# A change to a kernel

A Trainium2 kernel in raw Bass. Each change is traced through the code before it is run; then its result is given, and at the end why.

## The inputs

From the reference program:

~~~python
kernel_name = 'mk_metaformer_d2_conv_nhwc768_r2_d189d4'
~~~

The reference program's inputs, by name, type and shape:

~~~text
x: float32 [1, 32, 32, 384]
L0_conv_qkv_w: float32 [384, 1152]
L0_conv_qkv_b: float32 [1152]
L0_conv_proj_w: float32 [384, 384]
L0_conv_proj_b: float32 [384]
L0_conv_rel_pos_h: float32 [63, 32]
L0_conv_rel_pos_w: float32 [63, 32]
L0_ffn_Wr: float32 [384, 8]
L0_ffn_br: float32 [8]
L0_ffn_Wgu: float32 [8, 384, 768]
L0_ffn_bgu: float32 [8, 768]
L0_ffn_Wd: float32 [8, 384, 384]
L0_ffn_bd: float32 [8, 384]
L1_conv_w_qkv: float32 [640, 384]
L1_conv_w_out: float32 [384, 384]
L1_ffn_Wg_s: float32 [1, 384, 768]
L1_ffn_Wu_s: float32 [1, 384, 768]
L1_ffn_Wd_s: float32 [1, 768, 384]
L1_ffn_Wg_r: float32 [8, 384, 768]
L1_ffn_Wu_r: float32 [8, 384, 768]
L1_ffn_Wd_r: float32 [8, 768, 384]
L1_ffn_W_router: float32 [384, 8]
L1_ffn_expert_bias: float32 [8]
~~~

## The kernel

This version passes the check below. Parts that the changes do not touch are left out, as marked.

~~~python
from contextlib import ExitStack
import concourse.bass as bass
from concourse import mybir
F32 = mybir.dt.float32
F32R = mybir.dt.float32r
I32 = mybir.dt.int32
U32 = mybir.dt.uint32
ACT = mybir.ActivationFunctionType
ALU = mybir.AluOpType
AX = mybir.AxisListType
P = 128
GRID = 32
T = GRID * GRID
NT = T // P
C = 384
KC = C // P
D = 32
G = P // D
QK_SCALE = D ** -0.5
REL_SCALE = D ** 0.5
BANK = 512
HALF = T // BANK
WIN = 7
MASKED = -float(2 ** 100)
E = 8
# ... lines 26 to 31 left out
        self.eng, self.sem, self.n, self.off = eng, sem, 0, None
    def value(self):
        return self.n if self.off is None else self.off + self.n
    def wait(self, ins):
        self.n += 1
        ins.then_inc(self.sem, 1)
        self.eng.wait_ge(self.sem, self.value())
    def enter(self, turn, per_turn):
        self.first, self.per = self.n, per_turn
# ... lines 41 to 47 left out
        self.layer, self.I, self.slots = layer, inner, slots
        self.IC = inner // P
        self.blocks = ROUTED_BLOCKS
        self.blocks_before = layer * ROUTED_BLOCKS
def build(nc, x, qkv_w, qk_b, v_b, proj_w, proj_b, rel_both, Wr0, br0, Wgu0, bgu0, Wd0, bd0,
          w_qkv1, w_out1, Wg_s, Wu_s, Wd_s, Wg_r, Wu_r, Wd_r, Wr1, br1, out):
    ctx = ExitStack()
    base = [nc.sbuf_base + (-nc.sbuf_base) % 64]
# ... lines 56 to 65 left out
    with ctx:
        def sem(name):
            return ctx.enter_context(nc.semaphore(name))
        X = sb("X", [P, NT, C])
        lane = base[0]
        Xn = sb("Xn", [P, NT, C])
        expS = nc.alloc_sbuf_tensor_at("expS", [P, 4, 2 * BANK], F32, offset=lane)
        k_part0 = nc.alloc_sbuf_tensor_at("k_part0", [P, 2, 2, T], F32R, offset=lane)
        base[0] = lane + 4 * 4 * 2 * BANK
        XnT = sb("XnT", [P, KC, T])
        ident = sb("ident", [P, P])
        before = sb("before", [P, P])
        ones = sb("ones", [P, P])
        stats = sb("stats", [P, NT, 6])
        mv = sb("mv", [P, NT, 2])
        var_eps = sb("var_eps", [P, NT])
        std = sb("std", [P, NT])
        rstd = sb("rstd", [P, NT])
        router_w = sb("router_w", [P, 2, KC, E])
        router_b = sb("router_b", [P, 2])
        mask_const = nc.alloc_sbuf_tensor_at("mask_const", [P, T], F32, offset=base[0])
        logits_t = sb("logits_t", [P, T])
# ... lines 88 to 91 left out
        logits = sb("logits", [P, NT, E])
        top8 = sb("top8", [P, NT, 8])
        top8i = sb("top8i", [P, NT, 8], U32)
# ... lines 95 to 122 left out
        nmax = sb("nmax", [P, KC, G * NT])
        nmax_part = sb("nmax_part", [P, 2, G, NT // HALF])
        attT = XnT
        arena = base[0]
        STACK = 4 * G * T
# ... lines 128 to 135 left out
        PARTS = 4 * KC * 6 * T
        QA = [[at("QA00", [P, G, T], PARTS, F32R), at("QA01", [P, G, T], 0, F32R)]]
        KS = [[at("KS00", [P, G, T], PARTS + STACK, F32R), at("KS01", [P, G, T], STACK, F32R)]]
        QB = [[at("QB00", [P, G, T], PARTS + 2 * STACK, F32R), at("QB01", [P, G, T], 2 * STACK, F32R)]]
# ... lines 140 to 143 left out
        Wproj = [at("Wproj0", [P, KC, C], PARTS + 3 * STACK)]
# ... lines 145 to 180 left out
        base[0] = shared_base
# ... lines 182 to 186 left out
        PS = ctx.enter_context(nc.psum_tensor("PS", [P, 8, BANK], F32))
# ... lines 188 to 195 left out
        const_in = sem("const_in")
# ... lines 197 to 202 left out
        wproj_in = sem("wproj_in")
        x_biased = sem("x_biased")
# ... lines 205 to 211 left out
        var_ready = sem("var_ready")
        std_ready = sem("std_ready")
        xn_ready = sem("xn_ready")
        xT_psum = sem("xT_psum")
        xT_act = sem("xT_act")
        xT_dve = sem("xT_dve")
# ... lines 218 to 220 left out
        parts_stored = sem("parts_stored")
        k_stored = sem("k_stored")
        a_in = [sem("a_in0"), sem("a_in1")]
        b_in = [sem("b_in0"), sem("b_in1")]
# ... lines 225 to 228 left out
        max_done = sem("max_done")
# ... lines 230 to 235 stand in the diff
        added_dve = sem("added_dve")
        added_pool = sem("added_pool")
        sums_psum = sem("sums_psum")
        weighted_copied = sem("weighted_copied")
        sums_copied = sem("sums_copied")
        inverted = sem("inverted")
        normalised = sem("normalised")
        proj_psum = sem("proj_psum")
        proj_dve = sem("proj_dve")
        xs_zeroed = sem("xs_zeroed")
        zero_ready = sem("zero_ready")
        logits_psum = sem("logits_psum")
        logits_act = sem("logits_act")
        route_psum = sem("route_psum")
# ... lines 250 to 261 left out
        shared_psum = sem("shared_psum")
# ... lines 263 to 284 left out
        B_DMAS = [[16, 4, 4], [5, 5, 4]]
        W_LOAD = [16 * 4, 16 * 3]
        W_BEFORE = [0, E * W_LOAD[0]]
        PARTS_STORED = KC - 1
        K_DMAS = 2 * G
        def placed(dmas, layer, c):
            return 16 * sum(dmas[la][ch] for la in range(2) for ch in range(KC)
                            if (la, ch) <= (layer, c) and ch % 2 == c % 2)
# ... lines 293 to 304 left out
        EARLY_JOBS = [KC, KC + 1]
# ... lines 306 to 326 left out
        def rel_views(kind, lo, a, bank):
            src = PS[:, bank, 0:4 * KC * GRID].rearrange("p (r c n) -> p c r n", r=4, c=KC)
# ... lines 329 to 331 left out
        U = [len(units(0)), len(units(1))]
        PV_BEFORE = [0, KC * U[0]]
        TILES = G * NT // HALF
        BLOCKS = KC * HALF
        def pieces(hb):
            return TILES * HALF if 0 < hb < BLOCKS else TILES
# ... lines 338 to 344 stand in the diff
            return (0, T) if layer == 0 else (max(qt - 1, 0) * P, min(qt + 2, NT) * P)
        def pieces_at(hb, v):
            n, count = TILE_UNITS[hb // BLOCKS], pieces(hb)
            return range(count * v // n, count * (v + 1) // n) if v < n else range(0)
        def exp_tile(layer, c, u):
            n = (U[0] * c + u) % 3 if layer == 0 else u % 2
            return expS2[:, :, :] if n == 2 else expS[:, 2 * n:2 * n + 2, :]
# ... lines 352 to 363 stand in the diff
            return hb // HALF % KC, j // (NT // HALF), hb % HALF * (NT // HALF) + j % (NT // HALF)
        def piece_place(hb, i):
            if hb % BLOCKS == 0:
# ... lines 367 to 534 left out
        def _(pool):
# ... lines 536 to 583 left out
            for layer in range(2):
                if layer == 0:
                    pool.wait_ge(bias_in, 16 * 2)
                    pool.wait_ge(xn_ready, NT)
                    pool.tensor_tensor(X[:, :, :], X[:, :, :],
                                       p_bias[:, :].rearrange("p (a c) -> p a c", a=1).broadcast_to([P, NT, C]),
                                       ALU.add).then_inc(x_biased, 1)
                    for t in range(NT):
                        pool.wait_ge(v_copied, t + 1)
                        pool.tensor_tensor(V[:, t, :], V[:, t, :], v_bias[:, :], ALU.add).then_inc(v_biased, 1)
                if layer:
                    pool.wait_ge(job_dve, job_number(1, "k", 0))
                    for dst, src in ((KS[1][0][0:D], k_part(1, 0, False)), (KS[1][0][3 * D:P], k_part(1, 0, True))):
                        for g in range(G):
                            pool.dma_start(dst[:, g, :].bitcast(F32), src[D * g:D * g + D].bitcast(F32)).then_inc(k_in[1], 16)
# ... lines 599 to 605 stand in the diff
                        pool.wait_ge(sums_psum, hb - 1)
                    if v > 1:
                        pool.wait_ge(added_pool, adds_through(hb, v) - 1)
                    for pair in range(2):
# ... lines 610 to 612 left out
                        heads = slice(g0 % 2 * BANK, 2 * BANK)
                        acc = exp_acc[:, hb % 2, g0:2 * pair + 2, :].rearrange("p g n -> p (g n)")
                        pool.wait_ge(exp_done, 2 * (PER_HALF * hb + v) + pair + 1)
                        older = exp_tile(0, c, u - 1)[:, pair, heads] if v == 1 else acc
                        last = pool.tensor_tensor(acc, older, exp_tile(0, c, u)[:, pair, heads], ALU.add)
                    last.then_inc(added_pool, 1)
                def normalise(hb, cuts):
                    n = BANK // cuts
                    sums, weighted = norm_buffers(hb)
                    pool.wait_ge(weighted_copied, hb + 1)
                    for i in range(cuts):
                        pool.wait_ge(inverted, normalised_before(hb) + i + 1)
                        at_half = hb % HALF * BANK + i * n
                        pool.tensor_tensor(attT[:, hb // HALF % KC, at_half:at_half + n], weighted[:, i * n:(i + 1) * n],
                                           sums[:, i * n:(i + 1) * n], ALU.mult).then_inc(normalised, 1)
                for hb in range(BLOCKS * layer, BLOCKS * (layer + 1)):
# ... lines 629 to 635 stand in the diff
                pool.wait_ge(sums_psum, BLOCKS * (layer + 1))
                def load_weights(gate_up, down, dst_gu, dst_d, done):
                    for n, src in enumerate(gate_up):
                        width = 2 * m.I // len(gate_up)
                        pool.dma_start(dst_gu[:, :, n * width:(n + 1) * width],
                                       src.rearrange("(k p) n -> p k n", p=P)).then_inc(done, 16)
                    pool.dma_start(dst_d, down.rearrange("(k p) n -> p k n", p=P)).then_inc(done, 16)
                def expert(e, slot):
# ... lines 644 to 646 left out
                    if layer == 0:
                        pool.dma_start(bgu[:, slot, :], bgu0[bass.ds(e, 1)].rearrange("a n -> (a n)").partition_broadcast(P)).then_inc(w_in, 16)
# ... lines 649 to 655 stand in the diff
                    expert(q, q)
                if layer:
                    for f in range(m.IC):
# ... lines 659 to 664 left out
                for k in range(TOP):
                    for t in range(NT):
                        pool.indirect_dma_start(
                            xs[:, :], bass.IndirectOffsetOnAxis(ap=row_i[:, k, t:t + 1], axis=0),
# ... lines 669 to 675 stand in the diff
                    done = pool.value_load(end_i[layer][0:1, bass.ds(q, 1)], min_val=1, max_val=m.blocks)
                    pool.wait_ge(w_in, (q * W_LOAD[layer] + W_BEFORE[layer]))
                    pool.wait_ge(y_dve, done + m.blocks_before)
                    expert(q, q % m.slots)
                for par in range(2):
                    pool.wait_ge(y_stored[par], 16 * (layer + 1) * ((m.blocks + 1 - par) // 2))
                for t in range(NT):
                    if t >= 4 or layer:
                        pool.wait_ge(added, NT * layer + max(t - 3, 0))
                    for k in range(TOP):
                        pool.indirect_dma_start(
                            got[:, t % 4, k, :], None, ys[:, :],
# ... lines 688 to 709 stand in the diff
                if layer == 0:
                    act.wait_ge(qk_bias_in, 16)
                for n, (kind, a, b) in enumerate(jobs(layer)):
                    act.wait_ge(job_psum, JOBS[0] * layer + n + 1)
                    bank = job_bank(layer, n)
                    cols = slice(b * BANK, (b + 1) * BANK)
                    if kind == "q":
# ... lines 717 to 720 left out
                        else:
                            act.activation(q_part(1, a, False)[:, cols], PS[:, bank, :], ACT.Copy).then_inc(hi_act, 1)
                        continue
                    if kind == "k":
# ... lines 725 to 729 left out
                        else:
                            act.activation(k_part(1, a, False)[:, cols], PS[:, bank, :], ACT.Copy).then_inc(hi_act, 1)
                        continue
# ... lines 733 to 745 stand in the diff
                def unit_exp(c, unit, lo, hi, pair):
                    act.wait_ge(score_psum, unit * 2 + (2 * base + c * (2 * U[layer]) + pair + 1))
                    number = c * U[layer] + unit
                    if pair == 0 and layer:
                        act.wait_ge(pv_done, base + number - 1)
# ... lines 751 to 757 stand in the diff
                    act.activation(exp_tile(layer, c, unit)[:, pair, :].rearrange("p (b n) -> p b n", b=2)[:, :, lo:hi],
                                   PS[:, 2 * pair:2 * pair + 2, lo:hi], ACT.Exp, scale=QK_SCALE).then_inc(exp_done, 1)
# ... lines 760 to 763 left out
                def buffers_free(hb):
                    kept = 2 if layer == 0 else 1
                    if hb >= kept:
                        act.wait_ge(normalised, normalised_before(hb - kept + 1))
                def copy_weighted(hb):
                    c, half = hb // HALF % KC, hb % HALF
                    act.wait_ge(pv_done, base + U[layer] * c + U[layer] // 2 * (half + 1))
# ... lines 771 to 782 stand in the diff
                for c in range(KC):
                    for unit, (half, kt, lo, hi) in enumerate(units(layer)):
                        v = unit % per_half
# ... lines 786 to 799 stand in the diff
                def round_weights(chunks):
# ... lines 801 to 805 left out
                for half in range(HALF):
                    cols = slice(half * BANK, (half + 1) * BANK)
                    if layer:
                        if half:
                            act.wait_ge(xT_dve, 2 * (2 * layer + 2))
                        for kc in range(KC):
# ... lines 812 to 818 stand in the diff
                act.wait_ge(gap_ready, layer + 1)
                act.activation(weight[:, 1, :], gap[:, :], ACT.Exp).then_inc(exp_gap, 1)
                if layer:
                    round_weights(range(3, m.IC))
                o = m.blocks_before
                if layer:
                    for n in range(HALF * m.IC):
                        act.wait_ge(shared_psum, n + 1)
# ... lines 827 to 862 left out
                all_blocks(act, step)
# ... lines 864 to 885 stand in the diff
                if t % (NT // 2) == NT // 2 - 1:
                    st.wait(last)
            for layer in range(2):
# ... lines 889 to 896 left out
                for n, (kind, a, b) in enumerate(jobs(layer)):
                    bank = job_bank(layer, n)
                    cols = slice(b * BANK, (b + 1) * BANK)
# ... lines 900 to 911 left out
                def maxima(hb, some):
                    for i in some:
# ... lines 914 to 917 left out
                        if hb == 0:
                            src, dst = PS[:, bank:bank + 2, :], nmax[:, c, NT * g + qt:NT * g + qt + 1]
                        elif layer == 0:
                            src, dst = PS[:, bank, :], nmax_part[:, i % HALF, g, qt % (NT // HALF):qt % (NT // HALF) + 1]
                        else:
                            src, dst = PS[:, bank, 0:hi - lo], nmax[:, c, NT * g + qt:NT * g + qt + 1]
                        dve.tensor_reduce(dst, src, axis=AX.XY if hb == 0 else AX.X,
                                          op=ALU.max, negate=True).then_inc(max_done, 1)
                def merge(hb):
                    c, half = hb // HALF % KC, hb % HALF
                    dst = nmax[:, c, :].rearrange("p (g h n) -> p g h n", g=G, h=HALF)[:, :, half, :]
# ... lines 929 to 975 stand in the diff
                        cols = slice(half * BANK, (half + 1) * BANK)
                        for kc in range(KC):
                            dve.wait_ge(xn_hi_ready, KC * half + kc + 1)
# ... lines 979 to 991 stand in the diff
                for k in range(TOP):
                    last = dve.tensor_tensor(chosen[:, k],
                                             iota_e[:, :].rearrange("p (a e) -> p a e", a=1).broadcast_to([P, NT, E]),
                                             top_f[:, :, k:k + 1].broadcast_to([P, NT, E]), ALU.is_equal)
                st.wait(last)
                dve.tensor_tensor(picked[:, :, :], chosen[:, 0], chosen[:, 1], ALU.add).then_inc(picked_ready, 1)
                dve.wait_ge(exp_gap, layer + 1)
                st.wait(dve.tensor_scalar(weight[:, 0, :], weight[:, 1, :], 1.0, None, ALU.add))
                st.wait(dve.reciprocal(weight[:, 0, :], weight[:, 0, :]))
# ... lines 1001 to 1005 left out
                for r, shift in enumerate((1, 2, 4)):
                    src, dst = tile_cum[r], tile_cum[r + 1]
# ... lines 1008 to 1119 left out
        def _(pe):
            pe.wait_ge(ident_ready, 1)
            def run_jobs(layer, first, end):
                pe.wait_ge(wq_in[layer], 16)
                for n, (kind, a, b) in list(enumerate(jobs(layer)))[first:end]:
                    bank = job_bank(layer, n)
                    if layer == 0 and n >= LATE_JOBS + 2:
                        evacuated(pe, layer, n - 2)
                    elif n >= 8:
                        evacuated(pe, layer, n - 8)
                    if kind in ("q", "k"):
                        if layer == 0 and kind == "k" and (a, b) == (0, 0):
                            pe.wait_ge(wk_in, 16)
                        col = (0 if kind == "q" else C) + a * P
                        for kc in range(KC):
                            last = pe.matmul(PS[:, bank, :], Wqkv[layer][:, kc, col:col + P], XnT[:, kc, b * BANK:(b + 1) * BANK],
                                             start=kc == 0, stop=kc == KC - 1)
                    else:
                        if a == 0 and kind == "relh":
                            evacuated(pe, layer, HALF * KC - 1)
                            pe.wait_ge(rel_ready, 1)
                        for r in range(4):
                            i = 4 * a + r
                            rhs = (q32[:, :, i * GRID:(i + 1) * GRID] if kind == "relh" else
                                   q32[:, :, :].rearrange("p c (h w) -> p c h w", w=GRID)[:, :, :, i])
                            table = rel_diff[:, i] if kind == "relh" else relw_bd[:, i:i + GRID, :]
                            last = pe.matmul(PS[:, bank, r * KC * GRID:(r + 1) * KC * GRID].rearrange("p (c n) -> p c n", c=KC),
                                             table.rearrange("p j g -> p (j g)"), rhs, start=r == 0, stop=r == 3, skip_group_check=True)
# ... lines 1148 to 1173 stand in the diff
                v_col, v_width = (2 * C, C) if layer == 0 else (C + P, P)
                njobs = len(jobs(layer))
# ... lines 1176 to 1186 left out
                def max_piece(hb, i):
# ... lines 1188 to 1192 left out
                    if hb % BLOCKS == 0:
                        if i >= 3:
# ... lines 1195 to 1201 stand in the diff
                        last = pe.matmul(PS[:, bank + (k - lo) // BANK, 0:n], QA[layer][c % 2][:, g, qt * P:(qt + 1) * P],
                                         KS[layer][c % 2][:, g, k:k + n], start=True, stop=True)
                    last.then_inc(max_psum, 1)
                def maxima_rows(hb):
                    if 0 < hb < BLOCKS:
# ... lines 1207 to 1224 stand in the diff
                        g = 2 * pair + j
                        keys = KS[layer][c % 2][:, g, kt * P:(kt + 1) * P]
                        queries = slice(half * BANK + lo, half * BANK + hi)
# ... lines 1228 to 1232 left out
                def probabilities(c, u, g):
                    half, kt, lo, hi = units(layer)[u]
                    return exp_tile(layer, c, u)[:, g // 2, (g % 2) * BANK + lo:(g % 2) * BANK + hi]
                def weighted(c, u):
                    half, kt, lo, hi = units(layer)[u]
                    first, last_one = u % (U[layer] // 2) == 0, (u + 1) % (U[layer] // 2) == 0
                    pe.wait_ge(exp_done, 2 * (PV_BEFORE[layer] + U[layer] * c + u + 1))
                    if first and (layer or c or half):
                        pe.wait_ge(weighted_copied, 2 * (KC * layer + c) + half)
                    for g in range(G):
                        vcol = P * c + D * g if layer == 0 else D * g
                        last = pe.matmul(PS[D * g:D * g + D, 6, lo:hi], V[:, kt, vcol:vcol + D], probabilities(c, u, g),
                                         start=first, stop=last_one, skip_group_check=True)
                    last.then_inc(pv_done, 1)
                def sums(c, u):
                    half, kt, lo, hi = units(layer)[u]
                    first, last_one = u % (U[layer] // 2) == 0, (u + 1) % (U[layer] // 2) == 0
                    if first:
                        pe.wait_ge(sums_copied, 2 * (KC * layer + c) + half)
                    for g in range(G):
                        last = pe.matmul(PS[D * g:D * g + D, 7, lo:hi], ones[:, 0:D], probabilities(c, u, g),
                                         start=first, stop=last_one, skip_group_check=True)
                    if last_one:
# ... lines 1256 to 1273 stand in the diff
                for i in range(TILES):
                    max_piece(first_block, i)
# ... lines 1276 to 1283 left out
                for c in range(KC):
                    for u in range(U[layer]):
                        half, v = u // (U[layer] // 2), u % (U[layer] // 2)
                        coming = first_block + HALF * c + half + 1
                        last_block = coming == first_block + BLOCKS
                        some = [] if last_block else list(pieces_at(coming, v))
                        per = 2 if layer == 0 else 1
                        if some and some[0] == 0 and half == 1:
                            pe.wait_ge(a_in[(c + 1) % 2], placed(A_DMAS, layer, c + 1))
# ... lines 1293 to 1297 left out
                        if v == ROWS_AT[layer] and not last_block:
                            maxima_rows(coming)
                        if after[0] < KC:
# ... lines 1301 to 1306 stand in the diff
                        elif v == 1 and (c or half):
# ... lines 1308 to 1329 stand in the diff
                    pe.matmul(PS[:, 7, 0:NT * E], before[:, :], pk, start=True, stop=True)
                    pe.matmul(PS[:, 7, NT * E:2 * NT * E], ones[:, :], pk, start=True, stop=True).then_inc(rank_psum, 1)
# ... lines 1332 to 1334 left out
                else:
                    for n in range(HALF * m.IC):
                        half, f = n // m.IC, n % m.IC
                        cols = slice(half * BANK, (half + 1) * BANK)
# ... lines 1339 to 1440 left out
~~~

## The check

Each version is built for the chip and then run in the instruction-level simulator with its race detector on. The run must end, and the outputs must be finite and agree with the reference within bounds. A version can fail by a data race, a semaphore race, a deadlock, NaN or inf, wrong values, a read of memory that it has not written, or a refusal by the build. The simulator fills memory that was never written with NaN and refuses most reads of bytes that still belong to an earlier tile.

## Change 1, to the kernel above

~~~diff
--- before.py
+++ after.py
@@ -230,6 +230,7 @@
         max_merged = sem("max_merged")
         nmax_psum = sem("nmax_psum")
         nmax_act = sem("nmax_act")
+        nmax_dve = sem("nmax_dve")
         score_psum = sem("score_psum")
         exp_done = sem("exp_done")
         pv_done = sem("pv_done")
@@ -338,7 +339,6 @@
         def max_before(hb):
             return sum(pieces(n) for n in range(hb))
         TAIL_CUTS = 4
-        SUMS_AT = [2, 0]
         TILE_UNITS = [6, 3]
         ROWS_AT = [6, 3]
         def keys_of(layer, qt):
@@ -352,12 +352,29 @@
         def norm_buffers(hb):
             return (sum_exp2, weighted_exp2) if hb < BLOCKS and hb % 2 else (sum_exp, weighted_exp)
         PER_HALF = U[0] // HALF
+        POOL_ALL = 4
+        DIRECT = 2
         def adds_of(hb):
-            return PER_HALF - 1 if hb < BLOCKS - 1 else PER_HALF - 2
+            return PER_HALF - 1 if hb < BLOCKS - 1 else PER_HALF - 1 - DIRECT
         def adds_through(hb, v):
             return sum(adds_of(n) for n in range(hb)) + min(max(v, 1), adds_of(hb))
-        def dve_heads(hb):
-            return 1 if hb < BLOCKS - 1 else 2
+        def dve_adds_through(hb, v):
+            skipped = lambda n: POOL_ALL if n < BLOCKS - 1 else 0
+            return (sum(adds_of(n) - skipped(n) for n in range(hb))
+                    + max(min(max(v, 1), adds_of(hb)) - skipped(hb), 0))
+        def dve_heads(hb, v):
+            if hb == BLOCKS - 1:
+                return 2
+            return 0 if v <= POOL_ALL else 1
+        PROJ_V = [{5: (0, 1), 6: (2, 3)}, {3: (0, 1), 4: (2, 3)}]
+        RESIDUAL_V = [{6: (0, 1), 7: (2, 3)}, {4: (0, 1)}]
+        RECIP_V = [6, 4]
+        RECIP_V_LAST = [2, 1]
+        NORM_V_LAST = 3
+        ROUTE_BANK = [6, 1]
+        PROJ_BANK = [4, 5, 4, 5, 0, 1, 2, 3]
+        def xt_bank(n, half, kc):
+            return ([4, 5, 6], [7, 0, 1])[half][kc] if n % 2 else 3 * half + kc
         def normalised_before(hb):
             return (BLOCKS - 1 + TAIL_CUTS) * (hb // BLOCKS) + hb % BLOCKS
         def tile_of(hb, j):
@@ -599,7 +616,7 @@
                 def accumulate(hb, v):
                     if v == 0 or v > adds_of(hb):
                         return
-                    c, u, first = hb // HALF, hb % HALF * PER_HALF + v, dve_heads(hb)
+                    c, u, first = hb // HALF, hb % HALF * PER_HALF + v, dve_heads(hb, v)
                     if v == 1 and hb == 0:
                         pool.wait_ge(parts_stored, 16 * PARTS_STORED)
                     if v == 1 and hb >= 2:
@@ -629,7 +646,9 @@
                     if layer == 0:
                         for v in range(PER_HALF):
                             accumulate(hb, v)
-                    if hb > BLOCKS * layer:
+                            if hb == BLOCKS - 1 and v == NORM_V_LAST:
+                                normalise(hb - 1, 1)
+                    if hb > BLOCKS * layer and hb != BLOCKS - 1:
                         normalise(hb - 1, 1)
                 normalise(BLOCKS * (layer + 1) - 1, TAIL_CUTS)
                 m = moes[layer]
@@ -649,7 +668,7 @@
                         pool.dma_start(bd[:, slot, :], bd0[bass.ds(e, 1)].rearrange("a n -> (a n)").partition_broadcast(P)).then_inc(w_in, 16)
                 if layer:
                     load_weights([Wg_s, Wu_s], Wd_s, shared_gu[:, :, :], shared_d[:, :, :], shared_in)
-                early = 1 if layer else m.slots
+                early = 1 if layer else m.slots - 1
                 for q in range(early):
                     if q:
                         pool.wait_ge(w_in, W_BEFORE[layer] + q * W_LOAD[layer])
@@ -669,7 +688,8 @@
                             Xn[:, t, :], None).then_inc(scattered, 16)
                 for q in range(early, m.slots):
                     pool.wait_ge(w_in, W_BEFORE[layer] + q * W_LOAD[layer])
-                    pool.wait_ge(shared_psum, HALF * m.IC)
+                    if layer:
+                        pool.wait_ge(shared_psum, HALF * m.IC)
                     expert(q, q)
                 pool.wait_ge(tables_ready, layer + 1)
                 with pool.Fori(m.slots, E) as q:
@@ -688,22 +708,23 @@
                             bass.IndirectOffsetOnAxis(ap=row_i[:, k, t:t + 1], axis=0)).then_inc(got_in[t % 4], 16)
         @block.scalar
         def _(act):
+            def root(n, half):
+                act.wait_ge(var_ready, 2 * n + half + 1)
+                tiles = slice(NT // 2 * half, NT // 2 * (half + 1))
+                act.activation(std[:, tiles], var_eps[:, tiles], ACT.Sqrt).then_inc(std_ready, 1)
             def ln_and_transposes(n):
-                def root(half):
-                    act.wait_ge(var_ready, 2 * n + half + 1)
-                    tiles = slice(NT // 2 * half, NT // 2 * (half + 1))
-                    act.activation(std[:, tiles], var_eps[:, tiles], ACT.Sqrt).then_inc(std_ready, 1)
                 def copy(half, kc):
                     act.wait_ge(xT_psum, 6 * n + 3 * half + kc + 1)
-                    act.activation(XnT[:, kc, half * BANK:(half + 1) * BANK], PS[:, 3 * half + kc, :],
+                    act.activation(XnT[:, kc, half * BANK:(half + 1) * BANK], PS[:, xt_bank(n, half, kc), :],
                                    ACT.Copy).then_inc(xT_act, 1)
-                root(0)
-                if n % 2:
-                    root(1)
+                if n % 2 == 0:
+                    root(n, 0)
+                else:
+                    root(n, 1)
                 for kc in range(KC):
                     copy(0, kc)
                 if n % 2 == 0:
-                    root(1)
+                    root(n, 1)
                 copy(1, 0)
             for layer in range(2):
                 ln_and_transposes(2 * layer)
@@ -733,13 +754,12 @@
                     dst, src = rel_views(kind, False, a, bank)
                     act.activation(dst, src, ACT.Copy).then_inc(hi_act, 1)
                 base = PV_BEFORE[layer]
-                def copy_rows(c, half, pair):
+                def copy_rows(c, half):
                     hb = BLOCKS * layer + HALF * c + half
-                    if pair == 0:
-                        act.wait_ge(nmax_psum, hb + 1)
-                        act.wait_ge(b_in[c % 2], placed(B_DMAS, layer, c))
+                    act.wait_ge(nmax_psum, 2 * hb + 1)
+                    act.wait_ge(b_in[c % 2], placed(B_DMAS, layer, c))
                     rows = 1 if layer == 0 else D
-                    for g in (2 * pair, 2 * pair + 1):
+                    for g in range(2):
                         last = act.activation(QB[layer][c % 2][D:D + rows, g, half * BANK:(half + 1) * BANK],
                                               PS[D * g:D * g + rows, 4, :], ACT.Copy)
                     last.then_inc(nmax_act, 1)
@@ -751,7 +771,7 @@
                     elif pair == 0 and number >= 3:
                         hb, v = divmod(number - 3, PER_HALF)
                         act.wait_ge(pv_done, number - 2)
-                        act.wait_ge(added_dve, adds_through(hb, v))
+                        act.wait_ge(added_dve, dve_adds_through(hb, v))
                         act.wait_ge(added_pool, adds_through(hb, v))
                     elif pair == 0 and number == 2:
                         act.wait_ge(parts_stored, 16 * PARTS_STORED)
@@ -771,12 +791,11 @@
                     buffers_free(hb)
                     act.activation(norm_buffers(hb)[1][:, :], PS[:, 6, :], ACT.Copy).then_inc(weighted_copied, 1)
                 def copy_sums(hb):
-                    act.wait_ge(sums_psum, hb + 1)
+                    act.wait_ge(pv_done, base + U[layer] * (hb // HALF % KC) + U[layer] // 2 * (hb % HALF + 1))
                     buffers_free(hb)
                     act.activation(norm_buffers(hb)[0][:, :], PS[:, 7, :], ACT.Copy).then_inc(sums_copied, 1)
                 act.activation(warm[:, :], ones[:, 0:1], ACT.Exp)
-                copy_rows(0, 0, 0)
-                copy_rows(0, 0, 1)
+                copy_rows(0, 0)
                 if layer == 0:
                     act.wait_ge(k_stored, 16 * 2)
                 per_half = U[layer] // HALF
@@ -786,14 +805,16 @@
                         next_rows = v == per_half - 1 and HALF * c + half + 1 < BLOCKS
                         for pair in range(2):
                             unit_exp(c, unit, lo, hi, pair)
-                            if next_rows:
-                                copy_rows(c + half, 1 - half, pair)
+                            if next_rows and pair == 0:
+                                copy_rows(c + half, 1 - half)
                         hb = BLOCKS * layer + HALF * c + half
                         if v == 0 and (c or half):
                             copy_weighted(hb - 1)
-                        if v == SUMS_AT[layer] and (c or half):
+                        if layer and v == 0 and (c or half):
                             copy_sums(hb - 1)
-                copy_sums(BLOCKS * (layer + 1) - 1)
+                root(2 * layer + 1, 0)
+                if layer:
+                    copy_sums(BLOCKS * (layer + 1) - 1)
                 copy_weighted(BLOCKS * (layer + 1) - 1)
                 m = moes[layer]
                 ln_and_transposes(2 * layer + 1)
@@ -812,7 +833,7 @@
                             act.wait_ge(xT_act, 4 * (2 * layer + 1) + 3 + half)
                             act.activation(xn_hi[:, kc, cols], XnT[:, kc, cols], ACT.Copy).then_inc(xn_hi_ready, 1)
                     act.wait_ge(logits_psum, 2 * layer + half + 1)
-                    act.activation(logits_t[0:E, cols], PS[0:E, 6 + half, :], ACT.Identity,
+                    act.activation(logits_t[0:E, cols], PS[0:E, 2 + half, :], ACT.Identity,
                                    bias=router_b[0:E, layer:layer + 1]).then_inc(logits_act, 1)
                 if layer:
                     round_weights(range(1, 3))
@@ -864,22 +885,28 @@
         @block.vector
         def _(dve):
             st = Steps(dve, dve_step)
-            def normalise(n, half, eps):
+            def variances(n, half, eps):
                 tiles = range(NT // 2 * half, NT // 2 * (half + 1))
                 ts = slice(tiles[0], tiles[-1] + 1)
                 for t in tiles:
                     last = dve.bn_aggr(mv[:, t, :], stats[:, t, :])
                 st.wait(last)
                 dve.tensor_scalar(var_eps[:, ts], mv[:, ts, 1], eps, None, ALU.add).then_inc(var_ready, 1)
+            def scaled(n, half):
+                tiles = range(NT // 2 * half, NT // 2 * (half + 1))
+                ts = slice(tiles[0], tiles[-1] + 1)
                 dve.wait_ge(std_ready, 2 * n + half + 1)
                 st.wait(dve.reciprocal(rstd[:, ts], std[:, ts]))
                 for t in tiles:
                     dve.tensor_scalar(Xn[:, t, :], X[:, t, :], mv[:, t, 0:1], rstd[:, t:t + 1],
                                       ALU.subtract, ALU.mult).then_inc(xn_ready, 1)
+            def normalise(n, half, eps):
+                variances(n, half, eps)
+                scaled(n, half)
             def copy_transposes(n):
                 for kc in (1, 2):
                     dve.wait_ge(xT_psum, 6 * n + 3 + kc + 1)
-                    dve.tensor_copy(XnT[:, kc, BANK:2 * BANK], PS[:, 3 + kc, :]).then_inc(xT_dve, 1)
+                    dve.tensor_copy(XnT[:, kc, BANK:2 * BANK], PS[:, xt_bank(n, 1, kc), :]).then_inc(xT_dve, 1)
             def statistics(t, sem, count):
                 dve.wait_ge(sem, count)
                 last = dve.bn_stats(stats[:, t, :], X[:, t, :])
@@ -929,47 +956,75 @@
                     dve.wait_ge(max_done, max_before(hb + 1))
                     dve.tensor_tensor(dst, nmax_part[:, 0], nmax_part[:, 1], ALU.min).then_inc(max_merged, 1)
                 def reciprocals(hb, cuts):
-                    dve.wait_ge(sums_copied, hb + 1)
                     n, sums = BANK // cuts, norm_buffers(hb)[0]
+                    if layer == 0:
+                        dve.wait_ge(sums_psum, hb + 1)
+                        if hb >= 2:
+                            dve.wait_ge(normalised, normalised_before(hb - 1))
+                    else:
+                        dve.wait_ge(sums_copied, hb - BLOCKS + 1)
                     for i in range(cuts):
-                        dve.reciprocal(sums[:, i * n:(i + 1) * n], sums[:, i * n:(i + 1) * n]).then_inc(inverted, 1)
+                        src = PS[:, 7, i * n:(i + 1) * n] if layer == 0 else sums[:, i * n:(i + 1) * n]
+                        dve.reciprocal(sums[:, i * n:(i + 1) * n], src).then_inc(inverted, 1)
                 def accumulate(hb, v):
-                    if v == 0 or v > adds_of(hb):
+                    heads = dve_heads(hb, v)
+                    if v == 0 or v > adds_of(hb) or heads == 0:
                         return
                     c, u = hb // HALF, hb % HALF * PER_HALF + v
-                    heads = dve_heads(hb)
                     acc = exp_acc[:, hb % 2, 0:heads, :].rearrange("p g n -> p (g n)")
                     dve.wait_ge(exp_done, 2 * (PER_HALF * hb + v) + 1)
-                    if v == 1 and hb == 0:
-                        dve.wait_ge(parts_stored, 16 * PARTS_STORED)
-                    if v == 1 and hb >= 2:
+                    if v == 1:
                         dve.wait_ge(sums_psum, hb - 1)
-                    if v > 1:
-                        dve.wait_ge(added_dve, adds_through(hb, v) - 1)
+                    elif dve_heads(hb, v - 1) == 0:
+                        dve.wait_ge(added_pool, adds_through(hb, v - 1))
+                    else:
+                        dve.wait_ge(added_dve, dve_adds_through(hb, v) - 1)
                     older = exp_tile(0, c, u - 1)[:, 0, 0:heads * BANK] if v == 1 else acc
                     dve.tensor_tensor(acc, older, exp_tile(0, c, u)[:, 0, 0:heads * BANK], ALU.add).then_inc(added_dve, 1)
+                def copy_rows(hb):
+                    c = hb // HALF % KC
+                    dve.wait_ge(nmax_psum, 2 * hb + 2)
+                    dve.wait_ge(b_in[c % 2], placed(B_DMAS, layer, c))
+                    rows = 1 if layer == 0 else D
+                    for g in range(2, G):
+                        last = dve.tensor_copy(QB[layer][c % 2][D:D + rows, g, hb % HALF * BANK:(hb % HALF + 1) * BANK],
+                                               PS[D * g:D * g + rows, 4, :])
+                    last.then_inc(nmax_dve, 1)
+                def residual(t):
+                    dve.wait_ge(proj_psum, NT * layer + t + 1)
+                    if layer == 0:
+                        dve.wait_ge(x_biased, 1)
+                    dve.tensor_tensor(X[:, t, :], X[:, t, :], PS[:, PROJ_BANK[t], 0:C], ALU.add).then_inc(proj_dve, 1)
+                    statistics(t, proj_dve, NT * layer + t + 1)
                 first_block, end_block = BLOCKS * layer, BLOCKS * (layer + 1)
                 maxima(first_block, range(TILES))
+                copy_rows(first_block)
                 for hb in range(first_block, end_block):
+                    last = hb == end_block - 1
                     for v in range(U[layer] // HALF):
                         if layer == 0:
                             accumulate(hb, v)
-                        if hb + 1 < end_block:
+                        if not last:
                             maxima(hb + 1, pieces_at(hb + 1, v))
                             if layer == 0 and v == TILE_UNITS[0] - 1:
                                 merge(hb + 1)
-                        if v == ROWS_AT[layer] and hb > first_block:
+                            if v == ROWS_AT[layer]:
+                                copy_rows(hb + 1)
+                        if v == (RECIP_V_LAST if last else RECIP_V)[layer] and hb > first_block:
                             reciprocals(hb - 1, 1)
+                        if last:
+                            for t in RESIDUAL_V[layer].get(v, ()):
+                                residual(t)
+                if layer:
+                    for t in (2, 3):
+                        residual(t)
+                variances(2 * layer + 1, 0, 1e-5)
                 reciprocals(end_block - 1, TAIL_CUTS)
+                scaled(2 * layer + 1, 0)
+                for t in range(NT // HALF, NT):
+                    residual(t)
+                normalise(2 * layer + 1, 1, 1e-5)
                 m = moes[layer]
-                for t in range(NT):
-                    dve.wait_ge(proj_psum, NT * layer + t + 1)
-                    if layer == 0:
-                        dve.wait_ge(x_biased, 1)
-                    dve.tensor_tensor(X[:, t, :], X[:, t, :], PS[:, t, 0:C], ALU.add).then_inc(proj_dve, 1)
-                    statistics(t, proj_dve, NT * layer + t + 1)
-                    if t % (NT // 2) == NT // 2 - 1:
-                        normalise(2 * layer + 1, t // (NT // 2), 1e-5)
                 copy_transposes(2 * layer + 1)
                 if layer:
                     for half in range(HALF):
@@ -979,13 +1034,15 @@
                             dve.tensor_tensor(xn_lo[kc][:, cols], XnT[:, kc, cols], xn_hi[:, kc, cols].bitcast(F32),
                                               ALU.subtract).then_inc(xn_lo_ready, 1)
                 dve.wait_ge(pool_const, 1)
-                dve.wait_ge(route_psum, layer + 1)
-                st.wait(dve.tensor_copy(logits[:, :, :], PS[:, 6, 0:NT * E].rearrange("p (t e) -> p t e", e=E)))
-                for t in range(NT):
-                    last = dve.max(top8[:, t, :], logits[:, t, :])
-                st.wait(last)
-                for t in range(NT):
-                    last = dve.max_index(top8i[:, t, :], top8[:, t, :], logits[:, t, :])
+                for half in range(HALF):
+                    ts = slice(NT // HALF * half, NT // HALF * (half + 1))
+                    dve.wait_ge(route_psum, HALF * layer + half + 1)
+                    st.wait(dve.tensor_copy(logits[:, ts, :], PS[:, ROUTE_BANK[half], ts.start * E:ts.stop * E].rearrange("p (t e) -> p t e", e=E)))
+                    for t in range(ts.start, ts.stop):
+                        last = dve.max(top8[:, t, :], logits[:, t, :])
+                    st.wait(last)
+                    for t in range(ts.start, ts.stop):
+                        last = dve.max_index(top8i[:, t, :], top8[:, t, :], logits[:, t, :])
                 st.wait(last)
                 dve.tensor_tensor(gap[:, :], top8[:, :, 1], top8[:, :, 0], ALU.subtract).then_inc(gap_ready, 1)
                 st.wait(dve.tensor_copy(top_f[:, :, :], top8i[:, :, 0:2]))
@@ -1148,26 +1205,36 @@
                     last.then_inc(job_psum, 1)
             def transposes(n):
                 layer = n // 2
-                for half in range(HALF):
-                    if n % 2:
-                        pe.wait_ge(proj_dve, NT * layer + 3 * (half + 1))
+                def transpose(half):
                     for kc in range(KC):
                         for t in range(4 * half, 4 * half + 4):
                             pe.wait_ge(xn_ready, NT * n + t + 1)
-                            last = pe.transpose(PS[:, 3 * half + kc, (t % 4) * P:(t % 4 + 1) * P], Xn[:, t, kc * P:(kc + 1) * P], ident[:, :])
+                            last = pe.transpose(PS[:, xt_bank(n, half, kc), (t % 4) * P:(t % 4 + 1) * P], Xn[:, t, kc * P:(kc + 1) * P], ident[:, :])
                         last.then_inc(xT_psum, 1)
+                def copied(half):
                     pe.wait_ge(xT_act, 4 * n + 3 + half)
                     if half:
                         pe.wait_ge(xT_dve, 2 * (n + 1))
-                    if n % 2:
-                        pe.wait_ge(const_in, 16 * 4)
-                        pe.wait_ge(proj_dve, NT * layer + 7 + half)
-                        for kc in range(KC):
-                            last = pe.matmul(PS[0:E, 6 + half, :], router_w[:, layer, kc, :], XnT[:, kc, half * BANK:(half + 1) * BANK],
-                                             start=kc == 0, stop=kc == KC - 1)
-                        last.then_inc(logits_psum, 1)
-                    elif half == 0:
-                        run_jobs(layer, 0, EARLY_JOBS[layer])
+                if n % 2 == 0:
+                    transpose(0)
+                    copied(0)
+                    run_jobs(layer, 0, EARLY_JOBS[layer])
+                    transpose(1)
+                    copied(1)
+                    return
+                pe.wait_ge(normalised, normalised_before(BLOCKS * layer) + BLOCKS - 1 + TAIL_CUTS)
+                transpose(0)
+                pe.wait_ge(inverted, normalised_before(BLOCKS * layer) + BLOCKS - 1 + TAIL_CUTS)
+                pe.wait_ge(proj_dve, NT * layer + 6)
+                transpose(1)
+                for half in range(HALF):
+                    copied(half)
+                    pe.wait_ge(const_in, 16 * 4)
+                    pe.wait_ge(proj_dve, NT * layer + 7 + half)
+                    for kc in range(KC):
+                        last = pe.matmul(PS[0:E, 2 + half, :], router_w[:, layer, kc, :], XnT[:, kc, half * BANK:(half + 1) * BANK],
+                                         start=kc == 0, stop=kc == KC - 1)
+                    last.then_inc(logits_psum, 1)
             for layer in range(2):
                 transposes(2 * layer)
                 run_jobs(layer, EARLY_JOBS[layer], JOBS[layer])
@@ -1195,7 +1262,8 @@
                             pe.wait_ge(max_done, number - 2)
                     else:
                         if i == 0:
-                            pe.wait_ge(nmax_act, 2 * hb)
+                            pe.wait_ge(nmax_act, hb)
+                            pe.wait_ge(nmax_dve, hb)
                         pe.wait_ge(max_done, number if i == 0 else number - 1)
                     for k in range(lo, hi, BANK):
                         n = min(k + BANK, hi) - k
@@ -1207,18 +1275,19 @@
                         pe.wait_ge(max_merged, hb)
                     else:
                         pe.wait_ge(max_done, max_before(hb + 1))
-                    for n in range(NT // HALF):
-                        for g in range(G):
-                            c, column = hb // HALF % KC, NT * g + hb % HALF * (NT // HALF) + n
-                            last = pe.matmul(PS[D * g:D * g + D, 4, n * P:(n + 1) * P],
-                                             nmax[:, c, column:column + 1].broadcast_to([P, D]), ident[:, :],
-                                             start=n == 0, stop=n == NT // HALF - 1, skip_group_check=True)
-                    last.then_inc(nmax_psum, 1)
+                    for pair in range(2):
+                        for n in range(NT // HALF):
+                            for g in (2 * pair, 2 * pair + 1):
+                                c, column = hb // HALF % KC, NT * g + hb % HALF * (NT // HALF) + n
+                                last = pe.matmul(PS[D * g:D * g + D, 4, n * P:(n + 1) * P],
+                                                 nmax[:, c, column:column + 1].broadcast_to([P, D]), ident[:, :],
+                                                 start=n == 0, stop=n == NT // HALF - 1, skip_group_check=True)
+                        last.then_inc(nmax_psum, 1)
                 def scores(c, u, pair):
                     half, kt, lo, hi = units(layer)[u]
                     use = 2 * (PV_BEFORE[layer] + U[layer] * c + u) + pair
                     if u % (U[layer] // 2) == 0:
-                        pe.wait_ge(nmax_act, 2 * (BLOCKS * layer + HALF * c + half) + pair + 1)
+                        pe.wait_ge(nmax_dve if pair else nmax_act, BLOCKS * layer + HALF * c + half + 1)
                     if use >= 2:
                         pe.wait_ge(exp_done, use - 1)
                     for j in range(2):
@@ -1256,18 +1325,33 @@
                         last.then_inc(sums_psum, 1)
                 def totals(hb):
                     end = hb == BLOCKS - 1
-                    pe.wait_ge(added_dve, adds_through(hb, PER_HALF))
+                    pe.wait_ge(added_dve, dve_adds_through(hb, PER_HALF))
                     pe.wait_ge(added_pool, adds_through(hb, PER_HALF))
                     if hb:
-                        pe.wait_ge(sums_copied, hb)
+                        pe.wait_ge(inverted, hb)
                     for g in range(G):
                         last = pe.matmul(PS[D * g:D * g + D, 7, :], ones[:, 0:D], exp_acc[:, hb % 2, g, :],
                                          start=True, stop=not end, skip_group_check=True)
+                    if not end:
+                        last.then_inc(sums_psum, 1)
+                def direct_sums(u, end):
+                    pe.wait_ge(exp_done, 2 * (PV_BEFORE[0] + U[0] * (KC - 1) + u + 1))
+                    for g in range(G):
+                        last = pe.matmul(PS[D * g:D * g + D, 7, :], ones[:, 0:D], probabilities(KC - 1, u, g),
+                                         start=False, stop=end, skip_group_check=True)
                     if end:
-                        for g in range(G):
-                            last = pe.matmul(PS[D * g:D * g + D, 7, :], ones[:, 0:D], probabilities(KC - 1, U[0] - 1, g),
-                                             start=False, stop=True, skip_group_check=True)
-                    last.then_inc(sums_psum, 1)
+                        last.then_inc(sums_psum, 1)
+                def project(t):
+                    pe.wait_ge(normalised, normalised_before(BLOCKS * layer)
+                               + (BLOCKS - 1 if t < NT // HALF else BLOCKS + t - NT // HALF))
+                    if t == 0:
+                        pe.wait_ge(wproj_in, 16 * (layer + 1))
+                    if t in (2, 3):
+                        pe.wait_ge(proj_dve, NT * layer + t - 1)
+                    for kc in range(KC):
+                        last = pe.matmul(PS[:, PROJ_BANK[t], 0:C], attT[:, kc, t * P:(t + 1) * P], Wproj[layer][:, kc, :],
+                                         start=kc == 0, stop=kc == KC - 1)
+                    last.then_inc(proj_psum, 1)
                 pe.wait_ge(a_in[0], placed(A_DMAS, layer, 0))
                 pe.wait_ge(k_in[layer], 16 * K_DMAS)
                 first_block = BLOCKS * layer
@@ -1301,6 +1385,11 @@
                             scores(*after, 1)
                         for i in some[per:2 * per]:
                             max_piece(coming, i)
+                        direct = layer == 0 and last_block and v >= PER_HALF - DIRECT
+                        if direct:
+                            if v == PER_HALF - DIRECT:
+                                totals(BLOCKS - 1)
+                            direct_sums(u, v == PER_HALF - 1)
                         weighted(c, u)
                         if layer:
                             sums(c, u)
@@ -1308,22 +1397,20 @@
                             totals(HALF * c + half - 1)
                         for i in some[2 * per:]:
                             max_piece(coming, i)
-                if layer == 0:
-                    totals(BLOCKS - 1)
-                for t in range(NT):
-                    pe.wait_ge(normalised, (BLOCKS - 1 + TAIL_CUTS) * layer + (BLOCKS - 1 if t < NT // HALF else BLOCKS + t - NT // HALF))
-                    if t == 0:
-                        pe.wait_ge(wproj_in, 16 * (layer + 1))
-                    for kc in range(KC):
-                        last = pe.matmul(PS[:, t, 0:C], attT[:, kc, t * P:(t + 1) * P], Wproj[layer][:, kc, :],
-                                         start=kc == 0, stop=kc == KC - 1)
-                    last.then_inc(proj_psum, 1)
+                        if last_block:
+                            for t in PROJ_V[layer].get(v, ()):
+                                project(t)
+                for t in range(NT // HALF, NT):
+                    project(t)
                 m = moes[layer]
                 transposes(2 * layer + 1)
-                pe.wait_ge(logits_act, 2 * (layer + 1))
-                for t in range(NT):
-                    last = pe.transpose(PS[:, 6, t * E:(t + 1) * E], logits_t[0:E, t * P:(t + 1) * P], ident[0:E, 0:E])
-                last.then_inc(route_psum, 1)
+                for half in range(HALF):
+                    pe.wait_ge(logits_act, 2 * layer + half + 1)
+                    if half:
+                        pe.wait_ge(xT_act, 4 * (2 * layer + 1) + 4)
+                    for t in range(NT // HALF * half, NT // HALF * (half + 1)):
+                        last = pe.transpose(PS[:, ROUTE_BANK[half], t * E:(t + 1) * E], logits_t[0:E, t * P:(t + 1) * P], ident[0:E, 0:E])
+                    last.then_inc(route_psum, 1)
                 def ranks():
                     pe.wait_ge(picked_ready, layer + 1)
                     pk = picked[:, :, :].rearrange("p t e -> p (t e)")
~~~

### Trace

1. The hunks, in order.
   - New semaphore `nmax_dve`. `SUMS_AT` is dropped.
   - `POOL_ALL`, `DIRECT`, `dve_adds_through` and `dve_heads(hb, v)` re-split the layer 0 adds. New tables cover `PROJ_V`, `RESIDUAL_V`, `RECIP_V`, `ROUTE_BANK`, `PROJ_BANK` and `xt_bank`.
   - Pool: `normalise(4)` moves to v = 3 of block 5, `early` shrinks by one in layer 0, and a `shared_psum` wait becomes layer 1 only.
   - ACT: `root` is hoisted, `copy_rows` covers g = 0, 1, `copy_sums` runs only in layer 1 and waits on `pv_done`, and logits are read from banks 2 and 3.
   - DVE: `normalise` is split, reciprocals read bank 7 in layer 0, `copy_rows` covers g = 2, 3, residuals move early, and routing goes by halves.
   - PE: odd transposes use banks 4, 5, 6, 7, 0, 1; `nmax_psum` counts pairs; `totals` waits on `inverted`; `direct_sums` and `project` are new.

2. Layer 0 adds. `PER_HALF` is 8 (8 key tiles per half). For blocks 0 to 4, `adds_of` is 7. DVE adds at v = 5, 6, 7, and `dve_adds_through(hb, 8)` counts 7 - 4 = 3 per block, which agrees. Block 5 has 5 adds, v = 1..5, none skipped, so the total is 15 + 5 = 20. At v = 5 in block 0 head 0 was last written by Pool, and `dve.wait_ge(added_pool, adds_through(hb, v - 1))` covers four Pool adds. Units 6 and 7 of block 5 are added by `direct_sums`, which waits on `exp_done`. The counts hold.

3. Do the row copies still order? PE increments `nmax_psum` twice a block. ACT waits `2 * hb + 1` and reads partitions 0 to 63 of bank 4; DVE waits `2 * hb + 2` and reads 64 to 127. While ACT reads, PE may write quadrants 2 and 3 of the same bank. The Trainium skill's PSUM page says different quadrants of one bank may be accessed at the same time. Next use of the bank waits on `nmax_act >= hb` and `nmax_dve >= hb`; each is incremented once a block, so block 1 needs 1 from block 0.

4. Can layer 0's last block stall? PE `totals(4)` runs at v = 1 of block 5, giving `sums_psum` 5. DVE `reciprocals(4)` at v = 2 gives `inverted` 5; its `normalised_before(3)` = 3 was met earlier. ACT copies weighted(4) at v = 0. Pool normalises block 4 after its v = 3 add, giving `normalised` 5. PE `project(0)` at v = 5 needs 5. `project(2)` at v = 6 needs `proj_dve` 1, from DVE's `residual(0)` at v = 6, whose earlier adds end at v = 5. That order resolves.

5. Is ACT's early `root(1, 0)` circular? It needs `var_ready`, incremented by `variances` before DVE's last `reciprocals`, and the residuals 0 to 3 before it need only projections inside the PE loop. Copying weighted(5) follows, then Pool's four tail cuts, then projections 4 to 7. No cycle.

6. Odd transposes: banks 4 and 5 last held projections 0 to 3, and `xn_ready` for tiles 0 to 3 comes after residuals 0 to 3. Bank 6 is covered by the final `normalised`, which follows `weighted_copied`. Bank 7 is covered by `inverted`, banks 0 and 1 by `proj_dve` at 6, and logits banks 2 and 3 by 7 and 8. Route bank 6 follows `copied(0)`; bank 1 follows `xT_dve`.

7. Who increments `sums_copied` now? Only `copy_sums` does in the printed lines. Its calls read `if layer and v == 0 and (c or half):` and `if layer: copy_sums(BLOCKS * (layer + 1) - 1)`. Layer 0 therefore contributes 0, where the old code contributed 6. DVE's wait was rebased: `dve.wait_ge(sums_copied, hb - BLOCKS + 1)`, for block 6 a wait for 1. `totals` moved to `inverted`.

8. Which other wait names it? PE's `sums`, between two hunks and untouched:
   `if first: pe.wait_ge(sums_copied, 2 * (KC * layer + c) + half)`.
   It is called only under `if layer: sums(c, u)`. With layer = 1, c = 0, half = 0, KC = 3, it waits for 2 * 3 + 0 = 6. In the old code six layer 0 copies met this. Now the semaphore stands at 0 on arrival.

9. Could layer 1's own copies lift it? The first is `copy_sums(6)`, in ACT's loop at c = 0, half = 1, v = 0. It waits `pv_done >= base + U[1] // 2`, where `base` is `PV_BEFORE[1]`. PE has issued `weighted(0, 0)` only, so `pv_done` can reach `base + 1`. `U[1] // 2` is more than one: half 0 covers query tiles 0 to 3, whose windows span key tiles 0 to 4. PE must pass `sums(0, 0)` before `weighted(0, 1)`, as its queue runs in program order at a wait. ACT waits for PE and PE for ACT. Even all six layer 1 copies would be needed to reach 6, and the last of them follows the whole PE loop. Hence a certain hang at the first unit of layer 1.

10. A second fault in the same place: `copy_sums` in layer 1 now waits on `pv_done`, which `weighted(c, u)` increments before `sums(c, u)` is issued. At the end of a half ACT could read bank 7 while the last four ones-matmuls still write it; the old `sums_psum` wait closed this. `copy_weighted(hb - 1)` before it adds no order on `sums`. This would be a data race, but it lies after the wait of step 8, which never passes, so it is not reached.

11. Remaining places: Pool's layer 0 expert loads with `early = m.slots - 1` wait on `w_in`, and the consumers of the slots are in left-out lines. `DVE` reading PSUM bank 7 in a reciprocal has one PSUM input and an SBUF output, which is legal. Routing by halves waits `HALF * layer + half + 1` against one increment a half, which matches.

12. Weighing: the layer 0 paths traced close, with some neighbours unseen. In layer 1 the untouched PE wait for 6 on a semaphore that no longer counts layer 0 cannot be met on any schedule, and it precedes the `copy_sums` race. The expected failure is a deadlock with PE in `sums(0, 0)` of layer 1 and ACT, DVE and Pool behind it.

Verdict before the run: it deadlocks (chance of passing: 3 in 100).

### Result

The version deadlocked.

~~~text
DeadlockException: Deadlock detected!
simulate(): machine quiescent with 52 timeline(s) still parked — deadlock:
  core 0 I-1122: parked on SemWait { wait: SyncWait { sync_type: semaphore, id: 152, ant_name: Some("weighted_copied"), wait_mode: sem_ge_imm, wait_value: Some(7), wait_reg: None }, receive_overhead_ns: 8 }
  core 0 I-1994: parked on SemWait { wait: SyncWait { sync_type: semaphore, id: 146, ant_name: Some("score_psum"), wait_mode: sem_ge_imm, wait_value: Some(101), wait_reg: None }, receive_overhead_ns: 4 }
  core 0 I-3912: parked on SemWait { wait: SyncWait { sync_type: semaphore, id: 140, ant_name: Some("max_psum"), wait_mode: sem_ge_imm, wait_value: Some(195), wait_reg: None }, receive_overhead_ns: 7 }
[cut]
~~~

## Trying a fix

Steps 7 to 9 hold: PE's wait in `sums(0, 0)`, for 6, is beyond the cut. `score_psum` 101 is ACT at unit 2, pair 0; `weighted_copied` 7 is Pool's `normalise(6)`. The wait needs layer 1's own count; step 10's early bank 7 copy needs `sums_psum` back.

~~~diff
--- before.py
+++ after.py
@@ -792,5 +792,5 @@
                     act.activation(norm_buffers(hb)[1][:, :], PS[:, 6, :], ACT.Copy).then_inc(weighted_copied, 1)
                 def copy_sums(hb):
-                    act.wait_ge(pv_done, base + U[layer] * (hb // HALF % KC) + U[layer] // 2 * (hb % HALF + 1))
+                    act.wait_ge(sums_psum, hb + 1)
                     buffers_free(hb)
                     act.activation(norm_buffers(hb)[0][:, :], PS[:, 7, :], ACT.Copy).then_inc(sums_copied, 1)
@@ -1317,6 +1317,6 @@
                     half, kt, lo, hi = units(layer)[u]
                     first, last_one = u % (U[layer] // 2) == 0, (u + 1) % (U[layer] // 2) == 0
-                    if first:
-                        pe.wait_ge(sums_copied, 2 * (KC * layer + c) + half)
+                    if first and (c or half):
+                        pe.wait_ge(sums_copied, HALF * c + half)
                     for g in range(G):
                         last = pe.matmul(PS[D * g:D * g + D, 7, lo:hi], ones[:, 0:D], probabilities(c, u, g),
~~~

PE now enters block 6 without a copy to await, and each later block waits for 1 to 5, matching the copies made before it. Layer 0 leaves `sums_psum` at 6, so ACT's `hb + 1` starts rightly at 7 and follows the last ones-matmuls. The projections need only block 10's normalisation, so no cycle appears. The remaining risk is layer 1's routing: bank 1 may be reused by matmuls in left-out lines before DVE has read it. Chance of passing: 72 in 100.

The patched version failed with a data race.

~~~text
PsumBankConflict: PSUM bank conflict (core 0): DVE READ(PS) and the earlier PE WRITE(PS) both use PSUM bank 1, partitions 0-31, and nothing orders them: the earlier instruction is PE instruction #2277 and engine DVE is only synchronized with PE instructions through #2259. Two engines may not access one 2048-byte PSUM bank within the same 32-partition quadrant at the same time, reads included and whether or not their bytes overlap (here partitions 0-127 on PE and 0-127 on DVE): the bank is one single-ported RAM per partition and the hardware does not arbitrate. On trn2 the NEFF runs to completion and NRT reports TRAINIUM_NC_ERROR_TYPE_PSUM_COLLISION (NRT_EXEC_COMPLETED_WITH_ERR, code 1004), a colliding read can return corrupted data and a colliding Activation or DVE write is mostly dropped; measured for every pairing of a PE write, an Activation read or write and a DVE read or write in one block, clean across quadrants and across banks. Order the two with a semaphore wait, or put them on different banks. (neuron-cc's scheduler fences such pairs, in a pass concourse does not run; Tile 
~~~

### A second try, on top of the first

The deadlock is gone, and a fault that it hid shows. PE write #2277 and a DVE read meet in bank 1, while DVE is ordered only after PE through #2259. The printed read that fits is the second routing half: `ROUTE_BANK = [6, 1]`, new in the change, moves it from bank 6 to bank 1, and DVE waits only for `route_psum`. In layer 1 PE then goes on to the shared loop `for n in range(HALF * m.IC)`, whose matmuls are in left-out lines; they likely write bank 1 before DVE's copy. The message is cut. PE needs an order after that copy. `gap_ready` follows both halves' copies, since `st.wait` holds each, so PE waits for it before leaving the routing. That rests on no guess about which bank the shared loop leaves free.

~~~diff
--- before.py
+++ after.py
@@ -1412,4 +1412,5 @@
                         last = pe.transpose(PS[:, ROUTE_BANK[half], t * E:(t + 1) * E], logits_t[0:E, t * P:(t + 1) * P], ident[0:E, 0:E])
                     last.then_inc(route_psum, 1)
+                pe.wait_ge(gap_ready, layer + 1)
                 def ranks():
                     pe.wait_ge(picked_ready, layer + 1)
~~~

`gap_ready` rises once a layer, so `layer + 1` is 1 and then 2. Between `route_psum` and that increment DVE waits only for its own steps, so PE closes no cycle, and every routing read of banks 6 and 1 is over before a later PE write. The risk is that the conflict belongs to another DVE read of bank 1, or that a further bank conflict or order fault follows in the left-out shared and expert lines. Chance of passing: 80 in 100.

The patched version passed the check.

The run confirms the missing PE–DVE order and the reachable counts; the patched version was not run on a chip. The patch adds more order than needed: PE also waits for the top-8 work, where DVE's copies out of PSUM would be enough, and it waits in layer 0 too. Placing the conflict in that loop was a guess at left-out lines. `ROUTE_BANK` is another place to mend. No run tested the `sums_psum` hunk alone. The first try's sentence on the projections looks at `normalised` alone, and there it holds only for tiles 0 to 3: tiles 4 to 7 also need the tail cuts of block 11, which stand outside PE's loop and close no cycle.

## Why change 1 failed

A wait must be reachable by increments that do not themselves depend on it. The rule comes from the code; a chip would hang too (not run). Before the change, six layer 0 copies met the untouched wait in `sums`.

The second fault has its own rule: accesses by two engines to one PSUM bank in one quadrant, here a DVE read and a PE write, need an order, whichever comes first. The Trainium skill's PSUM page says that the hardware does not arbitrate: it raises a collision error, and colliding reads mostly get wrong data.

Before the change all routing transposes stood in bank 6, with one copy by DVE. The change put the second half in bank 1. `route_psum` orders only PE's earlier writes before DVE's copy. It does not hold back what PE writes next, and layer 1's shared loop, likely the writer, has no printed wait for that copy. `gap_ready` supplies the missing direction.

The trace in hindsight. Step 8 decided the first failure, and step 9 showed that layer 1's own copies cannot come first.

Steps 6 and 11 checked the routing only as far as bank 1 being free before its transposes and the `route_psum` count. Both hold, but neither asks what PE writes after the transposes while DVE still reads. The deadlock hid that conflict.

Step 3 has one slip: "reads partitions 0 to 63 of bank 4" and DVE "64 to 127" hold for layer 1. In layer 0 `rows = 1`, so ACT reads partitions 0 and 32, DVE 64 and 96. The quadrant argument stands.

Step 2's `PER_HALF` of 8 and step 9's window spans rest on the left-out `units`; the first fits the 101 in the message.

Step 10's `copy_sums` race was not reached, so no run tested it. The patched version does not have it: it waits on `sums_psum` again.

To carry over. When a change stops a semaphore's increments in one layer or phase, list every wait on that name, untouched lines included, and recount each absolute threshold. When it moves data to another PSUM bank, check the bank's next user on another engine, reader or writer, against the last access before it, as well as the earlier user. A deadlock hides whatever comes after it.
